# A change to a kernel

A Trainium2 kernel in Tile for eight cores. Each change is traced through the code before it is run; then its result is given, and at the end why.

## The inputs

From the reference program:

~~~python
kernel_name = 'mk_decoder_postln_d1_seqx_r4_7e9924'
~~~

The reference program's inputs, by name, type and shape, before any split over the cores:

~~~text
x: bfloat16 [4, 1024, 256]
ctx_1024: bfloat16 [4, 77, 256]
L0_attn_w_q: bfloat16 [256, 256]
L0_attn_w_k: bfloat16 [256, 256]
L0_attn_w_v: bfloat16 [256, 256]
L0_attn_w_o: bfloat16 [256, 256]
L0_xattn_Wq: bfloat16 [256, 256]
L0_xattn_bq: bfloat16 [256]
L0_xattn_Wk: bfloat16 [256, 256]
L0_xattn_bk: bfloat16 [256]
L0_xattn_Wv: bfloat16 [256, 256]
L0_xattn_bv: bfloat16 [256]
L0_ffn_gate_w: bfloat16 [256, 8]
L0_ffn_gate_b: bfloat16 [8]
L0_ffn_w1: bfloat16 [8, 256, 1024]
L0_ffn_b1: bfloat16 [8, 1024]
L0_ffn_w2: bfloat16 [8, 1024, 256]
L0_ffn_b2: bfloat16 [8, 256]
~~~

## The kernel

This version passes the check below. Lines that stand in the diff are not repeated here, as marked.

~~~python
import concourse.bass as bass
import concourse.tile as tile
from concourse import mybir
from concourse.masks import make_identity
F32 = mybir.dt.float32
F16 = mybir.dt.float16
BF = mybir.dt.bfloat16
I32 = mybir.dt.int32
ACT = mybir.ActivationFunctionType
ALU = mybir.AluOpType
AX = mybir.AxisListType
ET = mybir.EngineType
B8 = ("core_a", "core_b")
def input_shard_spec():
    return {"x": (B8, None, None), "ctx_1024": (B8, None, None)}
def kernel(tc, ins, outs):
    nc = tc.nc
    V, S, T, G = nc.vector, nc.scalar, nc.tensor, nc.gpsimd
    pid = nc.sync.partition_id()
    half = pid % 2
    cst = tc.alloc_tile_pool(name="cst", bufs=1)
    wk = tc.alloc_tile_pool(name="wk", bufs=2)
    ps = tc.alloc_tile_pool(name="ps", bufs=2, space=bass.MemoryType.PSUM)
    def sb(shape, dt, name):
        return cst.tile(shape, dt, name=name)
    x = ins["x"]
    xs = sb([128, 8, 256], BF, "xs")
    raw = {}
    def ldw(key, nm, eng):
        raw[key] = sb([128, 2, 256], BF, "w_" + key)
        eng.dma_start(out=raw[key][:], in_=ins[nm][:, :].rearrange("(t p) d -> p t d", p=128))
    ldw("q", "L0_attn_w_q", nc.scalar)
    ldw("k", "L0_attn_w_k", nc.scalar)
    nc.sync.dma_start(out=xs[:, 0:4, :], in_=x[0, bass.ds(half * 512, 512), :].rearrange("(p t) d -> p t d", p=128))
    nc.sync.dma_start(out=xs[:, 4:8, :], in_=x[0, bass.ds(512 - half * 512, 512), :].rearrange("(p t) d -> p t d", p=128))
    ldw("v", "L0_attn_w_v", nc.sync)
    ldw("o", "L0_attn_w_o", nc.sync)
    ctx = sb([77, 256], BF, "ctx")
    nc.sync.dma_start(out=ctx[:], in_=ins["ctx_1024"][0])
    for nm in ("Wq", "Wk", "Wv"):
        ldw("c" + nm, "L0_xattn_" + nm, nc.sync)
    bq = sb([128, 2, 1], BF, "bq")
    bk = sb([128, 2, 1], BF, "bk")
    bv = sb([1, 256], BF, "bv")
    gw = sb([128, 2, 8], BF, "gw")
    gb = sb([1, 8], BF, "gb")
    b2 = sb([8, 256], BF, "b2")
    w1 = sb([128, 8, 2, 1024], BF, "w1")
    w2 = sb([128, 8, 8, 256], BF, "w2")
    b1z = sb([128, 1024], BF, "b1z")
    sel = sb([128, 8, 256], BF, "sel")
    with nc.allow_non_contiguous_dma(reason="small"):
        nc.sync.dma_start(out=bq[:], in_=ins["L0_xattn_bq"][:].rearrange("(t p o) -> p t o", p=128, o=1))
        nc.sync.dma_start(out=bk[:], in_=ins["L0_xattn_bk"][:].rearrange("(t p o) -> p t o", p=128, o=1))
    nc.sync.dma_start(out=bv[:], in_=ins["L0_xattn_bv"][:].rearrange("(o d) -> o d", o=1))
    nc.sync.dma_start(out=gw[:], in_=ins["L0_ffn_gate_w"][:, :].rearrange("(t p) e -> p t e", p=128))
    nc.sync.dma_start(out=gb[:], in_=ins["L0_ffn_gate_b"][:].rearrange("(o d) -> o d", o=1))
    nc.sync.dma_start(out=b2[:], in_=ins["L0_ffn_b2"][:, :])
    idb = sb([128, 128], BF, "idb")
    make_identity(nc, idb[:])
    KT = sb([128, 4, 1024], F16, "KT")
    Qz = sb([128, 4, 2, 512], F16, "Qz")
    VA = sb([128, 8, 16, 32], F16, "VA")
    G.memset(VA[:].rearrange("p a b c -> p (a b c)").bitcast(F32), 0.0)
    G.memset(VA[:, :, :, 16:17], 1.0)
    mk = sb([128, 2], F32, "mk")
    for a in range(2):
        for r in range(4):
            V.memset(mk[32 * r:32 * r + 32, a:a + 1], 1.0 if r % 2 == a else 0.0)
    wT = {}
    for nm in ("q", "k"):
        wT[nm] = sb([128, 2, 16, 32], BF, "wT_" + nm)
        V.memset(wT[nm][:].rearrange("p a b c -> p (a b c)").bitcast(F32), 0.0)
    for nm in ("v", "cWq"):
        wT[nm] = sb([128, 2, 256], BF, "wT_" + nm)
    wo = sb([128, 2, 16, 32], BF, "wo")
    woT = sb([128, 4, 256], BF, "woT")
    blk = sb([128, 128], F32, "blk")
    V.memset(blk[:], 0.0)
    for j in range(4):
        V.memset(blk[32 * j:32 * j + 32, 32 * j + 16:32 * j + 17], 1.0)
    ones = sb([1, 128], BF, "ones")
    V.memset(ones[:], 1.0)
    one16 = sb([128, 1], F32, "one16")
    V.tensor_reduce(one16[:], idb[:, 16:128:32], axis=AX.X, op=ALU.add)
    onesb = sb([128, 128], BF, "onesb")
    V.memset(onesb[:], 1.0)
    mhalf = sb([128, 2], F32, "mhalf")
    V.memset(mhalf[:], -0.5)
    def ms(shape, dt, name):
        return ps.tile(shape, dt, name=name, tag="ms")
    xT = sb([128, 2, 1024], BF, "xT")
    def xt(c, pro=False):
        p = ps.tile([128, 2, 4, 2, 128], BF, name="tpx", tag="sc") if pro else None
        for dh in range(2):
            q = p[:, dh, :, 0] if pro else ms([128, 4, 128], BF, "tpx")[:]
            for t in range(4):
                T.transpose(q[:, t, :], xs[:, 4 * c + t, dh * 128:(dh + 1) * 128], idb[:])
            o = xT[:, dh, c * 512:(c + 1) * 512].rearrange("p (t f) -> p t f", t=4)
            if dh == 0 or not pro:
                V.tensor_copy(o, q)
            else:
                S.activation(o, q, ACT.Copy)
    def wt(key):
        p = ms([128, 2, 2, 128], BF, "tpw")
        for dh in range(2):
            for ot in range(2):
                T.transpose(p[:, dh, ot, :], raw[key][:, ot, dh * 128:(dh + 1) * 128], idb[:])
        if key == "q":
            S.activation(wT[key][:, :, :, 0:16], p[:].rearrange("p a o (h d) -> p a (o h) d", d=16), ACT.Copy)
        elif key == "k":
            V.tensor_copy(wT[key][:, :, :, 0:16], p[:].rearrange("p a o (h d) -> p a (o h) d", d=16))
        else:
            V.tensor_copy(wT[key][:], p[:].rearrange("p a o d -> p a (o d)"))
    ksum = sb([128, 4], F32, "ksum")
    def wg(nm, g, dh):
        return wT[nm][:, dh, 4 * g:4 * g + 4, :].rearrange("p h d -> p (h d)")
    def proj_k(g, c, act=False):
        kp = ps.tile([128, 512], F32, name="kp", tag="avB", bufs=1) if act else ms([128, 512], F32, "kp")
        for dh in range(2):
            T.matmul(kp[:], lhsT=wg("k", g, dh), rhs=xT[:, dh, c * 512:(c + 1) * 512], start=dh == 0, stop=dh == 1)
        if c == 0:
            V.tensor_reduce(ksum[:, g:g + 1], kp[:, 0:256], axis=AX.X, op=ALU.add, apply_absolute_value=True)
        if act:
            S.activation(KT[:, g, c * 512:(c + 1) * 512], kp[:], ACT.Identity, bias=one16[:])
        else:
            V.tensor_scalar(KT[:, g, c * 512:(c + 1) * 512], kp[:], one16[:], None, op0=ALU.add)
    qps = {}
    def proj_q1(g, act=False):
        qp = ps.tile([128, 512], F32, name="qp", tag="avA", bufs=1) if act else ms([128, 512], F32, "qp")
        for dh in range(2):
            T.matmul(qp[:], lhsT=wg("q", g, dh), rhs=xT[:, dh, 0:512], start=dh == 0, stop=False, skip_group_check=True)
        aq = wk.tile([128, 512], F16, name="aq")
        if act:
            S.activation(aq[:], qp[:], ACT.Abs)
        else:
            V.tensor_copy(aq[:], qp[:])
            aqi = aq[:].bitcast(mybir.dt.uint16)
            V.tensor_single_scalar(aqi, aqi, 0x7FFF, op=ALU.bitwise_and)
        qps[g] = qp, aq
    def proj_q2(g, act=False):
        qp, aq = qps.pop(g)
        bl = wk.tile([128, 128], F16, name="bl")
        V.tensor_scalar(bl[:], blk[:], ksum[:, g:g + 1], -2.0 / 256.0, op0=ALU.mult, op1=ALU.mult)
        T.matmul(qp[:], lhsT=bl[:], rhs=aq[:], start=False, stop=True, skip_group_check=True)
        if act:
            for cs in (slice(0, 256), slice(256, 512)):
                V.tensor_scalar(Qz[:, g, 0, cs], qp[:, cs], mk[:, 0:1], None, op0=ALU.mult)
                S.activation(Qz[:, g, 1, cs], qp[:, cs], ACT.Copy, scale=mk[:, 1:2])
        else:
            qt = wk.tile([128, 512], F16, name="qt")
            V.tensor_copy(qt[:], qp[:])
            V.tensor_scalar(Qz[:, g, 0, :], qt[:], mk[:, 0:1], None, op0=ALU.mult)
            V.tensor_scalar(Qz[:, g, 1, :], qt[:], mk[:, 1:2], None, op0=ALU.mult)
    def proj_v(kt):
        vp = ms([128, 2, 256], F32, "vp")
        for k2 in range(2):
            for dh in range(2):
                T.matmul(vp[:, k2, :], lhsT=xT[:, dh, (kt + k2) * 128:(kt + k2 + 1) * 128], rhs=wT["v"][:, dh, :],
                         start=dh == 0, stop=dh == 1)
        V.tensor_copy(VA[:, kt:kt + 2, :, 0:16], vp[:].rearrange("p k (h d) -> p k h d", d=16))
    ctxT = sb([128, 2, 77], BF, "ctxT")
    bkf = sb([128, 2, 1], F32, "bkf")
    K2T = sb([128, 2, 77], F16, "K2T")
    V2 = sb([77, 256], F16, "V2")
    GT = sb([128, 2, 77], F16, "GT")
    gbr = sb([1, 77], F16, "gbr")
    idh = sb([128, 128], F16, "idh")
    iotaf = sb([128, 128], F32, "iotaf")
    iob = sb([128, 128], BF, "iob")
    pidx = sb([128, 1], F32, "pidx")
    triu = sb([128, 128], BF, "triu")
    yb = [sb([128, 2, 2, 128], BF, "yb%d" % i) for i in range(2)]
    def late_consts():
        V.tensor_copy(idh[:], idb[:])
        G.iota(iotaf[:], [[1, 128]], base=0, channel_multiplier=0, allow_small_or_imprecise_dtypes=True)
        G.iota(pidx[:], [[0, 1]], base=0, channel_multiplier=1, allow_small_or_imprecise_dtypes=True)
        G.tensor_copy(iob[:], iotaf[:])
        V.tensor_scalar(triu[:], iotaf[:], pidx[:], None, op0=ALU.is_gt)
        G.memset(b1z[:], 0.0)
        nc.sync.dma_start(out=b1z[0:8, :], in_=ins["L0_ffn_b1"][:, :])
        for i in range(2):
            G.memset(yb[i][:].rearrange("p a t s -> p (a t s)"), 0.0)
        G.tensor_copy(sel[:], idb[:, 0:8].unsqueeze(2).broadcast_to([128, 8, 256]))
        G.tensor_copy(bkf[:], bk[:])
    def out_weights():
        G.memset(wo[:].rearrange("p a b c -> p (a b c)").bitcast(F32), 0.0)
        G.tensor_copy(wo[:, :, :, 0:16], raw["o"][:].rearrange("p t (h d) -> p t h d", d=16))
        yield
        for ot in range(2):
            p = ms([128, 4, 128], BF, "tpo")
            for g in range(4):
                T.transpose(p[:, g, :], wo[:, ot, 4 * g:4 * g + 4, :].rearrange("p h d -> p (h d)"), idb[:])
            V.tensor_copy(woT[:, :, ot * 128:(ot + 1) * 128], p[:])
            yield
    def context():
        wt("cWq")
        p = ms([128, 2, 128], BF, "tpc")
        for dh in range(2):
            T.transpose(p[:, dh, 0:77], ctx[:, dh * 128:(dh + 1) * 128], idb[:77, :77])
        V.tensor_copy(ctxT[:], p[:, :, 0:77])
        yield
        p = ms([128, 2, 77], F32, "k2p")
        for oh in range(2):
            for dh in range(2):
                T.matmul(p[:, oh, :], lhsT=raw["cWk"][:, dh, oh * 128:(oh + 1) * 128], rhs=ctxT[:, dh, :],
                         start=dh == 0, stop=dh == 1)
        for oh in range(2):
            V.tensor_scalar(K2T[:, oh, :], p[:, oh, :], bkf[:, oh, :], None, op0=ALU.add)
        yield
        p = ms([77, 256], F32, "v2p")
        for dh in range(2):
            T.matmul(p[:], lhsT=ctxT[:, dh, :], rhs=raw["cWv"][:, dh, :], start=dh == 0, stop=False)
        T.matmul(p[:], lhsT=ones[:, :77], rhs=bv[:], start=False, stop=True)
        V.tensor_copy(V2[:], p[:])
        yield
        p = ms([128, 2, 77], F32, "gp")
        for dh in range(2):
            for oh in range(2):
                T.matmul(p[:, dh, :], lhsT=wT["cWq"][:, oh, dh * 128:(dh + 1) * 128], rhs=K2T[:, oh, :],
                         start=oh == 0, stop=oh == 1)
        V.tensor_copy(GT[:], p[:])
        p = ms([1, 77], F32, "gbp")
        for oh in range(2):
# ... lines 225 to 232 stand in the diff
        def run_av(q):
            c, g, i, P = q
            q0, nq = CH[c]
            nk = 256 // nq
            if i == 0:
                cur["av"] = [ps.tile([128, nq], F32, name="av%d" % r, tag="av" + "AB"[r], bufs=1) for r in range(2)]
            av = cur["av"]
            for k in range(nk):
                kt = nk * i + k
                for j in range(4):
                    for r in range(2):
                        T.matmul(av[r][32 * j:32 * j + 32, :], lhsT=VA[64 * r:64 * r + 64, kt, 4 * g + j, :],
                                 rhs=P[64 * r:64 * r + 64, j // 2, k, j % 2, :], start=kt == 0, stop=kt == 7,
                                 skip_group_check=True, tile_position=(64 * r, 32 * j))
            if kt == 7:
                s = wk.tile([128, nq], F32, name="avs")
                V.tensor_copy(s[:], av[0][:])
# ... lines 250 to 258 stand in the diff
            for g in range(4):
                for i in range(8 // nk):
                    sc = ps.tile([128, 2, nk, 2, nq], F32, name="sc", tag="sc")
                    for k in range(nk):
                        kt = nk * i + k
                        for cc in range(4):
                            for r in range(2):
                                T.matmul(sc[32 * cc:32 * cc + 32, r, k],
                                         lhsT=KT[64 * r:64 * r + 64, g, kt * 128 + 32 * cc:kt * 128 + 32 * cc + 32],
                                         rhs=Qz[64 * r:64 * r + 64, g, :, q0:q0 + nq], start=True, stop=True,
                                         skip_group_check=True, tile_position=(64 * r, 32 * cc))
# ... lines 270 to 368 stand in the diff
        cnt = wk.tile([1, 8], F32, name="cnt")
# ... lines 370 to 438 stand in the diff
                else:
                    V.tensor_copy(o, i)
# ... lines 441 to 589 stand in the diff
                                           repeat="R p f -> S p R f")
# ... lines 591 to 598 stand in the diff
        xt(0, True)
        proj_q1(0, True)
# ... lines 601 to 630 stand in the diff
~~~

## The check

Each version is built for the chip and then run in the instruction-level simulator with its race detector on. The run must end, and the outputs must be finite and agree with the reference within bounds. A version can fail by a data race, a semaphore race, a deadlock, NaN or inf, wrong values, a read of memory that it has not written, or a refusal by the build. The simulator fills memory that was never written with NaN and refuses most reads of bytes that still belong to an earlier tile. Tile gives a tile its slot at its first write; tiles of one tag take their slots in the order in which the code first writes them, while other ready work may be reordered; a deadlock over slots is found when the kernel is built. The race detector takes semaphore waits and drains, with what follows from them, as order. Queue order serves between TensorE's matmuls and transposes, except in the row-tile case below; on another engine it does not order a compute instruction's write after an earlier compute instruction's read, whatever the distance. It also counts as data races, when nothing orders them, two engines on one PSUM bank and 32-partition quadrant, reads included; two matmuls from different row tiles of one tiling mode into one bank and quadrant; and two Pool instructions in which different Q7 cores both read or both write the same 16 partitions, the cores being counted from each operand's start partition. A wait on an engine's compute instruction covers its earlier compute instructions. Most reads of SBUF or PSUM bytes last written under another tensor's name are refused, padding included.

## Change 1, to the kernel above

~~~diff
--- before.py
+++ after.py
@@ -225,8 +225,9 @@
             T.matmul(p[:], lhsT=bq[:, oh, :], rhs=K2T[:, oh, :], start=oh == 0, stop=oh == 1)
         V.tensor_copy(gbr[:], p[:])
         yield
-    CH = [(0, 256), (256, 256)]
+    CH = [(0, 256), (256, 128), (384, 128)]
     AO = sb([128, 4, 512], F16, "AO")
+    RL = sb([128, 4, 16], F32, "RL")
     def attention():
         pend = []
         cur = {}
@@ -250,9 +251,9 @@
                 V.tensor_tensor(s[:], s[:], av[1][:], op=ALU.add)
                 lb = wk.tile([128, nq], F32, name="avl")
                 V.transpose(lb[:], s[:])
-                rr = wk.tile([128, nq // 32, 1], F32, name="rr")
-                V.reciprocal(rr[:, :, 0], lb[:, 16::32])
-                V.transpose(lb[:], rr[:].broadcast_to([128, nq // 32, 32]))
+                rr = RL[:, g, q0 // 32:(q0 + nq) // 32]
+                V.reciprocal(rr, lb[:, 16::32])
+                V.transpose(lb[:], rr.unsqueeze(2).broadcast_to([128, nq // 32, 32]))
                 G.tensor_tensor(AO[:, g, q0:q0 + nq], s[:], lb[:], op=ALU.mult)
         for c, (q0, nq) in enumerate(CH):
             nk = 256 // nq
@@ -270,99 +271,103 @@
                     P = wk.tile([128, 2, nk, 2, nq], BF, name="P", bufs=3)
                     S.activation(P[:], sc[:], ACT.Exp, scale=0.25)
                     pend.append((c, g, i, P))
+                    ended = None
                     if len(pend) > 2:
-                        run_av(pend.pop(0))
-                    yield
-        while pend:
-            run_av(pend.pop(0))
-        yield
-    x2s = [sb([128, 2, 256], F16, "x2s%d" % c) for c in range(2)]
-    res = [sb([128, 2, 256], BF, "res%d" % c) for c in range(2)]
-    def norm(y3, nm, dst):
-        mv = wk.tile([128, 2, 2], F32, name="mv" + nm)
-        for t in range(2):
+                        q = pend.pop(0)
+                        run_av(q)
+                        if q[1] == 3 and (q[2] + 1) * (256 // CH[q[0]][1]) == 8:
+                            ended = q[0]
+                    yield ended
+        for q in pend:
+            run_av(q)
+        yield len(CH) - 1
+    x2s = [sb([128, n // 128, 256], F16, "x2s%d" % c) for c, (_, n) in enumerate(CH)]
+    res = [sb([128, n // 128, 256], BF, "res%d" % c) for c, (_, n) in enumerate(CH)]
+    def norm(nt, y3, nm, dst):
+        mv = wk.tile([128, nt, 2], F32, name="mv" + nm)
+        for t in range(nt):
             st = wk.tile([128, 6], F32, name="st" + nm)
             V.bn_stats(st[:], y3[:, t, :])
             V.bn_aggr(mv[:, t, :], st[:])
-        ve = wk.tile([128, 2], F32, name="ve" + nm)
+        ve = wk.tile([128, nt], F32, name="ve" + nm)
         V.tensor_scalar_add(ve[:], mv[:, :, 1], 1e-5)
-        rs = wk.tile([128, 2], F32, name="rs" + nm)
-        G.tensor_tensor(rs[:], ve[:], mhalf[:], op=ALU.pow)
-        for t in range(2):
+        rs = wk.tile([128, nt], F32, name="rs" + nm)
+        G.tensor_tensor(rs[:], ve[:], mhalf[:, 0:nt], op=ALU.pow)
+        for t in range(nt):
             V.tensor_scalar(dst[:, t, :], y3[:, t, :], mv[:, t, 0:1], rs[:, t:t + 1], op0=ALU.subtract, op1=ALU.mult)
-    def transp(src, dst):
-        p = ms([128, 2, 2, 128], F16, "tpa")
-        for dh in range(2):
-            for t in range(2):
+    def transp(nt, src, dst):
+        p = ms([128, 2, nt, 128], F16, "tpa")
+        for dh in range(2):
+            for t in range(nt):
                 T.transpose(p[:, dh, t, :], src[:, t, dh * 128:(dh + 1) * 128], idh[:])
         V.tensor_copy(dst[:], p[:].rearrange("p a t f -> p a (t f)"))
     st = {}
     def chain(c):
-        cs = slice(2 * c, 2 * c + 2)
-        p = ms([128, 2, 256], F32, "op")
-        q0 = CH[c][0]
-        for t in range(2):
+        q0, nq = CH[c]
+        nt = nq // 128
+        t0 = q0 // 128
+        k = 0.55 + 0.225 * nt
+        p = ms([128, nt, 256], F32, "op")
+        for t in range(nt):
             for g in range(4):
                 T.matmul(p[:, t, :], lhsT=AO[:, g, q0 + t * 128:q0 + (t + 1) * 128], rhs=woT[:, g, :],
                          start=g == 0, stop=g == 3)
-        y = wk.tile([128, 2, 256], F32, name="y", tag="y", bufs=1)
-        V.tensor_tensor(y[:], p[:], xs[:, cs, :], op=ALU.add)
-        x1h = wk.tile([128, 2, 256], F16, name="x1h")
-        norm(y, "1", x1h)
-        yield
-        yield
-        x1T = wk.tile([128, 2, 256], F16, name="x1T")
-        transp(x1h, x1T)
-        yield
-        sp = ms([128, 2, 77], F32, "sp")
-        for t in range(2):
+        y = wk.tile([128, nt, 256], F32, name="y", tag="y", bufs=1)
+        V.tensor_tensor(y[:], p[:], xs[:, t0:t0 + nt, :], op=ALU.add)
+        x1h = wk.tile([128, nt, 256], F16, name="x1h")
+        norm(nt, y, "1", x1h)
+        yield 0.25 * nt, 4.3 * k
+        x1T = wk.tile([128, 2, nq], F16, name="x1T")
+        transp(nt, x1h, x1T)
+        yield 0.15 * nt, 0.9
+        sp = ms([128, nt, 77], F32, "sp")
+        for t in range(nt):
             for dh in range(2):
                 T.matmul(sp[:, t, :], lhsT=x1T[:, dh, t * 128:(t + 1) * 128], rhs=GT[:, dh, :], start=dh == 0, stop=False)
             T.matmul(sp[:, t, :], lhsT=ones[:], rhs=gbr[:], start=False, stop=True)
-        mx = wk.tile([128, 2], F32, name="mx")
+        mx = wk.tile([128, nt], F32, name="mx")
         V.tensor_reduce(mx[:], sp[:], axis=AX.X, op=ALU.max)
-        nm = wk.tile([128, 2], F32, name="nm")
+        nm = wk.tile([128, nt], F32, name="nm")
         V.tensor_scalar_mul(nm[:], mx[:], -1.0 / 16.0)
-        A = wk.tile([128, 2, 77], F16, name="A")
-        sm = wk.tile([128, 2], F32, name="sm")
-        for t in range(2):
+        A = wk.tile([128, nt, 77], F16, name="A")
+        sm = wk.tile([128, nt], F32, name="sm")
+        for t in range(nt):
             S.activation(A[:, t, :], sp[:, t, :], ACT.Exp, bias=nm[:, t:t + 1], scale=1.0 / 16.0, accum_out=sm[:, t:t + 1])
-        rc = wk.tile([128, 2], F32, name="rc")
+        rc = wk.tile([128, nt], F32, name="rc")
         V.reciprocal(rc[:], sm[:])
-        yield
-        p = ms([77, 2, 128], F16, "tA")
-        for t in range(2):
+        yield 0.13 * nt, 1.4 if fast[0] else 2.0
+        p = ms([77, nt, 128], F16, "tA")
+        for t in range(nt):
             T.transpose(p[:, t, :], A[:, t, :], idh[:])
-        AT = wk.tile([77, 2, 128], F16, name="AT")
+        AT = wk.tile([77, nt, 128], F16, name="AT")
         V.tensor_copy(AT[:], p[:])
-        yield
-        p = ms([128, 2, 256], F32, "xp")
-        for t in range(2):
+        yield 0.07 * nt, 0.8
+        p = ms([128, nt, 256], F32, "xp")
+        for t in range(nt):
             T.matmul(p[:, t, :], lhsT=AT[:, t, :], rhs=V2[:], start=True, stop=True)
-        y2 = wk.tile([128, 2, 256], F32, name="y2", tag="y", bufs=1)
-        for t in range(2):
+        y2 = wk.tile([128, nt, 256], F32, name="y2", tag="y", bufs=1)
+        for t in range(nt):
             V.scalar_tensor_tensor(y2[:, t, :], p[:, t, :], rc[:, t:t + 1], x1h[:, t, :], op0=ALU.mult, op1=ALU.add)
         x2h = x2s[c]
-        norm(y2, "2", x2h)
-        yield
-        yield
-        x2T = wk.tile([128, 2, 256], F16, name="x2T")
-        transp(x2h, x2T)
-        yield
-        lp = ms([128, 2, 8], F32, "lp")
-        for t in range(2):
+        norm(nt, y2, "2", x2h)
+        yield 0.13 * nt, 4.3 * k
+        x2T = wk.tile([128, 2, nq], F16, name="x2T")
+        transp(nt, x2h, x2T)
+        yield 0.15 * nt, 0.9
+        lp = ms([128, nt, 8], F32, "lp")
+        for t in range(nt):
             for dh in range(2):
                 T.matmul(lp[:, t, :], lhsT=x2T[:, dh, t * 128:(t + 1) * 128], rhs=gw[:, dh, :], start=dh == 0, stop=False)
             T.matmul(lp[:, t, :], lhsT=ones[:], rhs=gb[:], start=False, stop=True)
-        lg = wk.tile([128, 2, 8], F32, name="lg")
+        lg = wk.tile([128, nt, 8], F32, name="lg")
         V.tensor_copy(lg[:], lp[:])
-        m8 = wk.tile([128, 2, 8], F32, name="m8")
-        for t in range(2):
+        m8 = wk.tile([128, nt, 8], F32, name="m8")
+        for t in range(nt):
             V.max(m8[:, t, :], lg[:, t, :])
-        mask = wk.tile([128, 2, 8], BF, name="mask")
-        V.tensor_tensor(mask[:], lg[:], m8[:, :, 1:2].broadcast_to([128, 2, 8]), op=ALU.is_ge)
-        yield
-        pc = ms([128, 2, 2, 8], F32, "pc")
+        mask = wk.tile([128, nt, 8], BF, name="mask")
+        V.tensor_tensor(mask[:], lg[:], m8[:, :, 1:2].broadcast_to([128, nt, 8]), op=ALU.is_ge)
+        yield 0.12 * nt, 1.1
+        pc = ms([128, 2, nt, 8], F32, "pc")
         mf = mask[:].rearrange("p t e -> p (t e)")
         T.matmul(pc[:, 0].rearrange("p t e -> p (t e)"), lhsT=triu[:], rhs=mf, start=True, stop=True)
         T.matmul(pc[:, 1].rearrange("p t e -> p (t e)"), lhsT=onesb[:], rhs=mf, start=True, stop=True)
@@ -370,69 +375,64 @@
         V.tensor_reduce(cnt[:], pc[0:1, 1].rearrange("p t e -> p e t"), axis=AX.X, op=ALU.max)
         cnti = wk.tile([1, 8], I32, name="cnti")
         V.tensor_single_scalar(cnti[:], cnt[:], 1.0, op=ALU.max)
-        pos = wk.tile([128, 2, 8], F32, name="pos")
+        pos = wk.tile([128, nt, 8], F32, name="pos")
         V.scalar_tensor_tensor(pos[:], pc[:, 0], 1.0, mask[:], op0=ALU.add, op1=ALU.mult)
         V.tensor_scalar_add(pos[:], pos[:], -1.0)
-        OH = wk.tile([128, 2, 8, 128], BF, name="OH", bufs=1)
-        for e in range(2):
-            for t in range(2):
+        OH = wk.tile([128, nt, 8, 128], BF, name="OH", bufs=1)
+        for e in range(8):
+            for t in range(nt):
                 V.tensor_scalar(OH[:, t, e, :], iob[:], pos[:, t, e:e + 1], None, op0=ALU.is_equal)
-        lm = wk.tile([128, 2, 8], F32, name="lm")
-        V.tensor_tensor(lm[:], lg[:], m8[:, :, 0:1].broadcast_to([128, 2, 8]), op=ALU.subtract)
-        ex = wk.tile([128, 2, 8], F32, name="ex")
+        lm = wk.tile([128, nt, 8], F32, name="lm")
+        V.tensor_tensor(lm[:], lg[:], m8[:, :, 0:1].broadcast_to([128, nt, 8]), op=ALU.subtract)
+        ex = wk.tile([128, nt, 8], F32, name="ex")
         S.activation(ex[:], lm[:], ACT.Exp)
-        em = wk.tile([128, 2, 8], F32, name="em")
-        V.tensor_tensor(em[:], ex[:], mask[:], op=ALU.mult)
-        es = wk.tile([128, 2], F32, name="es")
-        V.tensor_reduce(es[:], em[:], axis=AX.X, op=ALU.add)
-        er = wk.tile([128, 2, 1], F32, name="er")
-        V.reciprocal(er[:, :, 0], es[:])
-        TW = wk.tile([128, 2, 8, 2], BF, name="TW")
-        V.tensor_tensor(TW[:, :, :, 1], em[:], er[:].broadcast_to([128, 2, 8]), op=ALU.mult)
-        G.tensor_copy(TW[:, :, :, 0], pidx[:].unsqueeze(2).broadcast_to([128, 2, 8]))
-        for e in range(2, 8):
-            for t in range(2):
-                V.tensor_scalar(OH[:, t, e, :], iob[:], pos[:, t, e:e + 1], None, op0=ALU.is_equal)
-        C8 = wk.tile([128, 2, 8], BF, name="C8")
-        V.tensor_copy(C8[:], TW[:, :, :, 1])
-        st[c] = OH, TW, cnti, C8
-        yield
+        st[c] = OH, cnti, mask, ex
+        yield 0.07, 0.5 + 1.3 * nt
     fast = [False]
     ysb = sb([128, 8, 2, 256], BF, "ysb")
     def moe(c):
-        OH, TW, cnti, C8 = st.pop(c)
+        OH, cnti, mask, ex = st.pop(c)
+        nt = CH[c][1] // 128
+        per = 4 // nt
         _, regs = nc.values_load_multi_w_load_instructions(
             cnti[0:1, 0:8], engines=(ET.PE, ET.DVE, ET.Activation), min_val=1, max_val=128,
             skip_runtime_bounds_check_because="counts of 128 tokens clamped to at least 1")
-        base = 16 * c
-        def shapes(eng, spec):
+        def shapes(eng, mults):
             one = eng.to_reg(1)
-            cs_ = {k: eng.to_reg(k) for k in sorted({m for _, m in spec} - {1} | {128})}
+            consts = {k: eng.to_reg(k) for k in sorted({m for m in mults if m > 1} | {128})}
+            spec = [(regs[e], m) for e in range(8) for m in mults]
             handles = []
             for q in range(0, len(spec), 4):
                 part = spec[q:q + 4]
-                rg = [eng.shape_register(base + q + i) for i in range(len(part))]
-                eng.move_shape(rg, [[(one, n), (cs_[128], cs_[m]) if m > 1 else (one, one), (one, one), (one, one)]
+                rg = [eng.shape_register(16 * (c % 2) + q + i) for i in range(len(part))]
+                eng.move_shape(rg, [[(one, n), (consts[128], consts[m]) if m > 1 else (one, one), (one, one), (one, one)]
                                     for n, m in part])
                 handles += rg
-            return handles
-        hT = shapes(T, [(regs[e], m) for e in range(8) for m in (2, 1)])
-        hV = shapes(V, [(regs[e], m) for e in range(8) for m in (4, 8)])
-        hS = shapes(S, [(regs[e], m) for e in range(8) for m in (4, 8)])
-        tw = ms([128, 2, 8, 2], F32, "twp")
-        for t in range(2):
-            for e in range(8):
-                T.matmul(tw[:, t, e, :], lhsT=OH[:, t, e, :], rhs=TW[:, t, e, :], start=True, stop=True)
-        tws = wk.tile([128, 2, 8, 2], F32, name="tws")
-        V.tensor_copy(tws[:], tw[:])
-        CT = wk.tile([128, 2, 8, 128], BF, name="CT", bufs=1)
-        xgs, hh, yts, acc = {}, {}, {}, []
-        def ev(e, on_act, out, in_, relu=False, wide=0):
+            return {(e, m): handles[len(mults) * e + i] for e in range(8) for i, m in enumerate(mults)}
+        hT = shapes(T, sorted({1, nt}))
+        hV = shapes(V, [2 * nt, 8] if nt == 2 or fast[0] else [2, 4])
+        hS = shapes(S, [2 * nt, 8]) if nt == 2 or fast[0] else None
+        em = wk.tile([128, nt, 8], F32, name="em")
+        V.tensor_tensor(em[:], ex[:], mask[:], op=ALU.mult)
+        es = wk.tile([128, nt], F32, name="es")
+        V.tensor_reduce(es[:], em[:], axis=AX.X, op=ALU.add)
+        er = wk.tile([128, nt, 1], F32, name="er")
+        V.reciprocal(er[:, :, 0], es[:])
+        TW = wk.tile([128, nt, 8, 2], BF, name="TW")
+        V.tensor_tensor(TW[:, :, :, 1], em[:], er[:].broadcast_to([128, nt, 8]), op=ALU.mult)
+        G.tensor_copy(TW[:, :, :, 0], pidx[:].unsqueeze(2).broadcast_to([128, nt, 8]))
+        C8 = wk.tile([128, nt, 8], BF, name="C8")
+        V.tensor_copy(C8[:], TW[:, :, :, 1])
+        tws = wk.tile([128, nt, 8, 2], F32, name="tws")
+        CT = wk.tile([128, nt, 8, 128], BF, name="CT", bufs=1)
+        c8s = wk.tile([8, nt, 128], BF, name="c8s")
+        xgs, hh, yts, acc, todo = {}, {}, {}, [], []
+        def ev(e, on_act, m, out, in_, relu=False):
             if on_act and fast[0]:
-                r = hS[2 * e + wide]
+                r = hS[e, m]
                 S.activation(out.shape_from_register(r), in_.shape_from_register(r), ACT.Relu if relu else ACT.Copy)
             else:
-                r = hV[2 * e + wide]
+                r = hV[e, m]
                 o, i = out.shape_from_register(r), in_.shape_from_register(r)
                 if relu:
                     V.tensor_scalar(o, i, 0.0, None, op0=ALU.max)
@@ -441,149 +441,162 @@
         def flat(a):
             return a.rearrange("p a t s -> p (a t) s")
         def gather(e):
-            xg = ms([128, 2, 2, 128], F32, "xg")
-            r1 = hT[2 * e + 1]
+            xg = ms([128, 2, nt, 128], F32, "xg")
+            r1 = hT[e, 1]
             for dh in range(2):
-                for t in range(2):
+                for t in range(nt):
                     T.matmul(xg[:, dh, t, :].shape_from_register(r1), lhsT=x2s[c][:, t, dh * 128:(dh + 1) * 128],
                              rhs=OH[:, t, e, :].shape_from_register(r1), start=True, stop=True)
-            xgs[e] = wk.tile([128, 2, 2, 128], BF, name="xgs")
-            ev(e, False, flat(xgs[e][:]), flat(xg[:]))
-        def up(e, part):
-            if part == 0:
-                hh[e] = wk.tile([128, 8, 2, 128], BF, name="h")
-            r2 = hT[2 * e]
-            wide = fast[0]
-            if wide:
-                hw = ps.tile([128, 4, 2, 128], F32, name="hw", tag="sc")
-            for f in range(4):
-                fc = 4 * part + f
-                if wide:
-                    hp = hw[:, f]
-                else:
-                    if f % 2 == 0:
-                        hw = ms([128, 2, 2, 128], F32, "hp")
-                    hp = hw[:, f % 2]
+            xgs[e] = wk.tile([128, 2, nt, 128], BF, name="xgs")
+            ev(e, False, 2 * nt, flat(xgs[e][:]), flat(xg[:]))
+        def up_bank(e, hw, f0, n):
+            r2 = hT[e, nt]
+            for f in range(n):
+                fc = f0 + f
                 for dh in range(2):
-                    T.matmul(hp.shape_from_register(r2), lhsT=w1[:, e, dh, fc * 128:(fc + 1) * 128],
-                             rhs=xgs[e][:, dh].shape_from_register(r2), start=dh == 0, stop=False)
-                T.matmul(hp.shape_from_register(r2), lhsT=b1z[:, fc * 128:(fc + 1) * 128],
-                         rhs=sel[:, e].rearrange("p (t s) -> p t s", t=2).shape_from_register(r2), start=False, stop=True)
-                if not wide and f % 2 == 1:
-                    ev(e, False, flat(hh[e][:, fc - 1:fc + 1]), flat(hw[:]), True)
-            if wide:
-                ev(e, part == 1, flat(hh[e][:, 4 * part:4 * part + 4]), flat(hw[:]), True, 1)
+                    T.matmul(hw[:, f].shape_from_register(r2) if nt == 2 else hw[:, f, 0].shape_from_register(r2),
+                             lhsT=w1[:, e, dh, fc * 128:(fc + 1) * 128],
+                             rhs=(xgs[e][:, dh] if nt == 2 else xgs[e][:, dh, 0]).shape_from_register(r2),
+                             start=dh == 0, stop=False)
+                se = sel[:, e, 0:nt * 128].rearrange("p (t s) -> p t s", t=nt)
+                T.matmul(hw[:, f].shape_from_register(r2) if nt == 2 else hw[:, f, 0].shape_from_register(r2),
+                         lhsT=b1z[:, fc * 128:(fc + 1) * 128],
+                         rhs=(se if nt == 2 else se[:, 0]).shape_from_register(r2), start=False, stop=True)
+        def up(e):
+            hh[e] = wk.tile([128, 8, nt, 128], BF, name="h")
+            if fast[0]:
+                n = 2 * per
+                for i in range(8 // n):
+                    hw = ps.tile([128, n, nt, 128], F32, name="hw", tag="sc")
+                    up_bank(e, hw, n * i, n)
+                    ev(e, (e + i) % 2 == 1 if nt == 1 else i == 1, 8, flat(hh[e][:, n * i:n * i + n]), flat(hw[:]), True)
+                    yield
+            else:
+                for i in range(8 // per):
+                    hw = ms([128, per, nt, 128], F32, "hp")
+                    up_bank(e, hw, per * i, per)
+                    ev(e, False, 4, flat(hh[e][:, per * i:per * i + per]), flat(hw[:]), True)
+                    if i % 2 == 1:
+                        yield
         def down(e):
-            r2 = hT[2 * e]
-            yT = ms([128, 2, 2, 128], F32, "yT")
+            r2 = hT[e, nt]
+            yT = ms([128, 2, nt, 128], F32, "yT")
             for q in range(2):
                 for dh in range(2):
                     for fc in range(4 * q, 4 * q + 4):
-                        T.matmul(yT[:, dh].shape_from_register(r2), lhsT=w2[:, e, fc, dh * 128:(dh + 1) * 128],
-                                 rhs=hh[e][:, fc].shape_from_register(r2), start=q == 0 and dh == 0 and fc == 0,
-                                 stop=q == 1 and fc == 7, skip_group_check=True)
+                        T.matmul((yT[:, dh] if nt == 2 else yT[:, dh, 0]).shape_from_register(r2),
+                                 lhsT=w2[:, e, fc, dh * 128:(dh + 1) * 128],
+                                 rhs=(hh[e][:, fc] if nt == 2 else hh[e][:, fc, 0]).shape_from_register(r2),
+                                 start=q == 0 and dh == 0 and fc == 0, stop=q == 1 and fc == 7, skip_group_check=True)
             yts[e] = yb[e % 2]
-            ev(e, True, flat(yts[e][:]), flat(yT[:]))
-            for t in range(2):
-                V.tensor_scalar(CT[:, t, e, :], iob[:], tws[:, t, e, 0:1], tws[:, t, e, 1:2], op0=ALU.is_equal, op1=ALU.mult)
+            ev(e, True, 2 * nt, flat(yts[e][:, :, 0:nt]), flat(yT[:]))
+        def weights(e):
+            for t in range(nt):
+                G.tensor_scalar(CT[:, t, e, :], iob[:], tws[:, t, e, 0:1], tws[:, t, e, 1:2], op0=ALU.is_equal, op1=ALU.mult)
         def turn(e):
-            yp = (ps.tile([128, 2, 256], BF, name="yp", tag="avB", bufs=1) if fast[0] else ms([128, 2, 256], BF, "yp"))
-            for t in range(2):
+            yp = (ps.tile([128, nt, 256], BF, name="yp", tag="avB", bufs=1) if fast[0] else ms([128, nt, 256], BF, "yp"))
+            for t in range(nt):
                 for dh in range(2):
                     T.transpose(yp[:, t, dh * 128:(dh + 1) * 128], yts[e][:, dh, t, :], idb[:])
             if fast[0]:
-                S.activation(ysb[:, e], yp[:], ACT.Copy)
+                S.activation(ysb[:, e, 0:nt], yp[:], ACT.Copy)
             else:
-                V.tensor_copy(ysb[:, e], yp[:])
-        todo = []
-        def scatter():
-            if not fast[0]:
-                return
+                V.tensor_copy(ysb[:, e, 0:nt], yp[:])
+            todo.append(e)
+        def scatter(limit):
             if not acc:
-                p = ms([8, 2, 128], BF, "c8t")
-                for t in range(2):
-                    T.transpose(p[:, t, :], C8[:, t, :], idb[:])
-                c8s = wk.tile([8, 2, 128], BF, name="c8s")
-                V.tensor_copy(c8s[:], p[:])
-                acc.append(ps.tile([128, 2, 256], F32, name="acc", tag="avA", bufs=1))
-                for t in range(2):
+                acc.append(ps.tile([128, nt, 256], F32, name="acc", tag="avA", bufs=1) if fast[0]
+                           else ms([128, nt, 256], F32, "acc"))
+                for t in range(nt):
                     T.matmul(acc[0][:, t, :], lhsT=c8s[:, t, :], rhs=b2[:], start=t == 0, stop=False, skip_group_check=True)
-            while todo:
+            for _ in range(min(limit, len(todo))):
                 e = todo.pop(0)
-                for t in range(2):
+                for t in range(nt):
                     T.matmul(acc[0][:, t, :], lhsT=CT[:, t, e, :], rhs=ysb[:, e, t, :], start=False, stop=True,
                              skip_group_check=True)
         gather(0)
-        yield
+        yield 0.1, 0.5
+        tw = ms([128, nt, 8, 2], F32, "twp")
+        for t in range(nt):
+            for e in range(8):
+                T.matmul(tw[:, t, e, :], lhsT=OH[:, t, e, :], rhs=TW[:, t, e, :], start=True, stop=True)
+        V.tensor_copy(tws[:], tw[:])
+        p = ms([8, nt, 128], BF, "c8t")
+        for t in range(nt):
+            T.transpose(p[:, t, :], C8[:, t, :], idb[:])
+        V.tensor_copy(c8s[:], p[:])
+        yield 0.25 * nt, 0.3
+        u = 0.3 + 0.12 * nt
         for e in range(8):
-            up(e, 0)
-            if e > 0:
-                turn(e - 1)
-            yield
-            up(e, 1)
-            if e > 0:
-                todo.append(e - 1)
-                scatter()
+            for i, _ in enumerate(up(e)):
+                if i == 0:
+                    if e > 0:
+                        turn(e - 1)
+                    weights(e)
+                    if nt == 2:
+                        yield u, 0.1
             if e < 7:
                 gather(e + 1)
-            yield
+            if fast[0] and e > 0:
+                scatter(8)
+            yield u, 0.2
             down(e)
-            yield
+            yield u, 0.2
         turn(7)
-        todo.append(7)
-        scatter()
-        y3 = wk.tile([128, 2, 256], F32, name="y3", tag="y", bufs=1)
+        while todo:
+            yield 0.3, 0.3
+            scatter(2)
+        y3 = wk.tile([128, nt, 256], F32, name="y3", tag="y", bufs=1)
         V.tensor_tensor(y3[:], acc[0][:], x2s[c][:], op=ALU.add)
-        norm(y3, "3", res[c])
-        yield
-    def run(g):
-        for _ in g:
-            pass
+        norm(nt, y3, "3", res[c])
+        share(c)
     def load_moe():
         for e in range(8):
             nc.sync.dma_start(out=w1[:, e], in_=ins["L0_ffn_w1"][e].rearrange("(t p) f -> p t f", p=128))
             nc.sync.dma_start(out=w2[:, e], in_=ins["L0_ffn_w2"][e].rearrange("(t p) d -> p t d", p=128))
     def side_a():
         proj_v(0)
-        yield
+        yield 0.3, 0.9
         xt(1)
-        yield
+        yield 0.3, 0.9
         proj_k(0, 1)
-        yield
+        yield 0.3, 0.9
         proj_v(2)
-        yield
+        yield 0.3, 0.9
         proj_q1(1)
-        yield
+        yield 0.3, 0.9
         proj_v(4)
-        yield
+        yield 0.3, 0.9
         proj_k(1, 0)
-        yield
+        yield 0.3, 0.9
         proj_q2(1)
         proj_v(6)
-        yield
+        yield 0.3, 0.9
         late_consts()
-        yield
+        yield 0.0, 0.9
         proj_k(1, 1)
-        yield
+        yield 0.3, 0.9
         ow = out_weights()
         for g in (2, 3):
             proj_q1(g)
-            yield
+            yield 0.3, 0.9
             proj_k(g, 0)
-            yield
+            yield 0.3, 0.9
             proj_q2(g)
-            yield
+            yield 0.3, 0.9
             proj_k(g, 1)
-            yield
-            yield
+            yield 0.3, 1.9
             next(ow, None)
             next(ow, None)
-            yield
-        yield from ow
-        yield from context()
-    load_moe()
-    every = [sb([128, 8, 512], BF, "every%d" % c) for c in range(2)]
+            yield 0.3, 1.0
+        for _ in ow:
+            yield 0.3, 0.9
+        for _ in context():
+            yield 0.3, 0.9
+    every = [sb([128, 8, 2 * n], BF, "every%d" % c) for c, (_, n) in enumerate(CH)]
     def share(c):
+        nt = CH[c][1] // 128
+        t0 = CH[c][0] // 128
         with tc.collective(replica_groups=[list(range(8))], shared_outs=[every[c][:]], sems=1) as cc:
             (recv,) = cc.sems
             cc.remote_dma_broadcast_einops(every[c][:], res[c][:].rearrange("p t d -> p (t d)"), remote_sem=recv,
@@ -591,8 +604,9 @@
             cc.wait_inc(recv, 16, acquire=[every[c][:]])
         of = outs[0][:, :, :].rearrange("b (h p t) d -> p (b h) t d", p=128, h=2)
         for r in range(0, 8, 4):
-            nc.sync.dma_start(out=of[:, r:r + 4, 2 * c:2 * c + 2, :],
-                              in_=every[c][:, r:r + 4, :].rearrange("p r (t d) -> p r t d", t=2))
+            nc.sync.dma_start(out=of[:, r:r + 4, t0:t0 + nt, :],
+                              in_=every[c][:, r:r + 4, :].rearrange("p r (t d) -> p r t d", t=nt))
+    load_moe()
     with tc.manual_schedule(engines={ET.PE, ET.Activation, ET.DVE}):
         wt("q")
         wt("k")
@@ -601,30 +615,48 @@
         proj_k(0, 0, True)
         wt("v")
         proj_q2(0, True)
-        att = attention()
-        a, b = side_a(), None
-        for step in range(65):
-            next(att)
-            if step < 34:
-                next(a, None)
-            elif step < 50:
-                if b is None:
-                    run(a)
-                    b = chain(0)
-                next(b, None)
+        now = [0.0]
+        live = []
+        def start(key, gen, lag=0.0):
+            live.append([key, gen, now[0] + lag])
+            live.sort(key=lambda s: s[0])
+        def eligible():
+            moes = [s for s in live if s[0][0] == 2][:1]
+            return [s for s in live if s[0][0] != 2] + moes
+        def step():
+            for s in eligible():
+                if s[2] <= now[0]:
+                    got = next(s[1], None)
+                    if got is None:
+                        live.remove(s)
+                        if s[0][0] == 1:
+                            start((2, s[0][1]), moe(s[0][1]))
+                        return 0.0
+                    s[2] = now[0] + got[0] + got[1]
+                    return got[0]
+            return None
+        start((0, 0), side_a())
+        for ended in attention():
+            if ended is not None:
+                start((1, ended), chain(ended), 2.6 if ended < 2 else 1.5)
+            used = 0.0
+            for _ in range(3):
+                got = step()
+                if got is None:
+                    break
+                used += got
+                if got > 0.0:
+                    break
+            now[0] += max(0.96, 0.42 + (0.19 if used else 0.0) + used)
+        fast[0] = True
+        for _ in range(1000):
+            if not live:
+                break
+            used = step()
+            if used is None:
+                now[0] = max(now[0], min(s[2] for s in eligible()))
             else:
-                if step == 50:
-                    run(b)
-                    b = moe(0)
-                next(b)
-        fast[0] = True
-        a = chain(1)
-        while True:
-            x1_, x2_ = next(a, "end"), next(b, "end")
-            if x1_ == "end" and x2_ == "end":
-                break
-        share(0)
-        run(moe(1))
-        share(1)
+                now[0] += used
+        assert not live
     for p_ in (ps, wk, cst):
         p_.release()
~~~

### Trace

1. Hunks in the diff's order.
 - `CH` becomes (0,256), (256,128), (384,128). `RL` [128,4,16] F32 is new in SBUF and replaces `rr`.
 - `attention` yields `ended`.
 - `norm`, `transp` and `chain` take `nt`. They yield pairs (cost, lag).
 - `OH` (tag OH, `bufs=1`) is now filled for all eight experts inside `chain`.
 - `moe`: shape registers use base `16 * (c % 2)`. `up` is a generator, `acc` may come from `ms`, `weights` moves to Pool, and `share(c)` is called at the end.
 - `side_a` yields pairs. `every` and `share` are sized by chunk.
 - The fixed 65-step driver becomes a simulated clock, `now`, with a priority list `live`.

2. PSUM of the smaller chunks. `sc` [128,2,nk,2,nq] is 4096 bytes per partition for nq=256, nk=1 and for nq=128, nk=2. Index `r` steps 512 fp32, one bank, in both cases. The row tiles `r` therefore stay in separate banks. Each write has `start=True` and nothing accumulates across `k`. In `run_av`, `kt == 0` occurs once per chunk and group. This closes.

3. `RL`: does the transpose read bytes nobody wrote? `V.reciprocal(rr, lb[:, 16::32])` writes nq//32 columns at q0//32. That is 0..7, 8..11 and 12..15, which fits the 16. The next line reads the same slice. Closed by that reciprocal.

4. `ended`. Iterations n=0..31 belong to chunk 0, 32..47 to chunk 1, 48..63 to chunk 2, and n=64 is the tail. `pend` pops item n-2, so item 31 goes at n=33 (`ended`=0) and item 47 at n=49 (`ended`=1: i=3, (3+1)*2=8). The tail yields 2. Each chain starts once.

5. The clock, first trips. Does `side_a` still run ahead of attention?
 - n=0, now=0: `proj_v(0)`, then `yield 0.3, 0.9` sets `s[2]`=1.2. `now` grows by max(0.96, 0.42+0.19+0.3)=0.96.
 - n=1, now=0.96: 1.2 is not due, so `step` gives None.
 - n=2, now=1.92: `xt(1)`, next due at 3.12.
 - n=3, now=2.88: nothing.
 - n=4, now=3.84: attention's body is emitted first, then `proj_k(0, 1)`.

 So a side step comes only at every second iteration, where the old loop did one each.

6. Consequence at n=4. Here i=4 and kt=4, so the score matmul reads `KT[64*r:64*r+64, 0, 512:640]`. The prologue's `proj_k(0, 0, True)` wrote only columns 0..511. Columns 512..1023 come from `proj_k(0, 1)`, emitted after this read. `KT` has no memset in the printed lines, so these bytes are unwritten. Likewise g=1 begins at n=8, while `proj_q2(1)` is side call 8, at n=14, so `Qz[:, 1]` is unwritten too. This is a real fault, met when the program runs.

7. `side_a` has 24 yields.
 - Calls 1..8 fall at n=0..14, `late_consts` at n=16 and `proj_k(1, 1)` at n=17.
 - The g=2 block runs over n=19..28 and the g=3 block over n=30..39. `context` runs from n=41 to about n=47.
 - `chain(0)` is started at n=33 (now=31.68) and is due at 34.28. The side step takes n=36, so the chain's first step is at n=37.
 - That step reads `woT` columns 128..255, which `out_weights` writes only at n=39. This is the same kind of fault.

8. `OH` has one slot; do lifetimes overlap? Its readers are in `moe(c)`: the `tw` matmuls and `gather(e)`, the last being `gather(7)` during e=6.
 - `chain(0)` after its first step at about 35.5 has delays 4.8+1.2+2.26+0.94+4.56+1.2+1.34+3.17=19.5. With rounding to iterations, `moe(0)` begins no earlier than about now=55, probably nearer 59.
 - `gather(7)` follows two opening yields, three per expert for e=0..5 and one in e=6, about the 22nd resume. Each advances `now` by about 1.15 under attention (0.61+0.54), or about 0.7 once fast. That places it past 70.

9. `chain(1)` starts at n=49, now about 48, with lag 2.6. Its delays before the `OH` step, with nt=1 and k=0.775, are 3.58+1.05+2.13+0.87+3.46+1.05+1.22=13.4. With rounding the `OH` step falls at about 64 to 68. Its key (1,1) sorts before (2,0), so it goes first when due. The `V.tensor_scalar(OH[:, t, e, :], ...)` of `chain(1)` is thus emitted before `gather(7)` of `moe(0)`.

10. What does that write wait for? Chunk 0's tile must be released, which needs `gather(7)` on PE. PE reaches it only after earlier experts, whose `xg` slots and `hw` tiles are emptied by `ev` on V. Those `ev` calls, emitted later, stand behind the `OH` write on V, since `tc.manual_schedule(engines={ET.PE, ET.Activation, ET.DVE})` covers V and PE. V waits on PE and PE waits on V: a cycle. The old code had `chain(1)` reach `OH` at its tenth resume after 15 steps of `moe(0)`, by when `gather(7)` (step 21) was out.

11. Does the finding depend on the approximate times? `chain(2)` begins after the tail with lag 1.5 and reaches `OH` roughly 14 units later, ahead of `moe(1)` by priority. `eligible` holds `moe(1)` until all of `moe(0)` is done, and `gather(7)` of `moe(1)` lies further still. So `OH` of chunk 2 is asked for while chunk 1's still has unissued readers. The same cycle forms a second time without the first.

12. Remaining places. `hS = None` with nt=1 would break if `fast` flipped inside `moe(1)`, but `moe(1)` starts only after `moe(0)`, which is still running when attention ends, so `fast` is already True. For the same reason `acc` is taken from `avA`, not `ms`. Registers alternate 0 and 16 while the MoEs run one after another. The Pool `weights` operands are all SBUF. `CT` has one slot but serves successive MoEs. No fault here.

13. Weighing. Two faults stand: the slot cycle on `OH`, and reads ahead of their writers, those of `KT`, `Qz` and `woT` among them. The slot cycle is found while the kernel is being built, before any simulation, so it ranks first. The unwritten reads would come next. The forecast is a deadlock over the single `OH` slot.

Verdict before the run: it deadlocks (chance of passing: 4 in 100).

### Result

The version deadlocked.

~~~text
concourse.bass_interp.DeadlockException: Deadlock detected!
Tile OH_2726 (needed by I-2727, InstTensorScalarPtr from kernel.py::384) is waiting for a slot of tag 'OH' (without tag= or offset=, a tile's tag is its name) of pool 'wk' (bufs=1); all of that tag's slots are held by OH_2184.
If the tiles on a line above must be live at the same time, raise bufs= for their tag or give some of them another tag.
Core 0, ins I-2728, InstTensorScalarPtr from kernel.py::384 deadlocked waiting for instruction I-2727, InstTensorScalarPtr from kernel.py::384 to start in instruction I-2728
Core 0, ins I-2729, InstTensorScalarPtr from kernel.py::384 deadlocked waiting for instruction I-2728, InstTensorScalarPtr from kernel.py::384 to start in instruction I-2729
Core 0, ins I-2736, InstTensorTensor from kernel.py::386 deadlocked waiting for instruction I-2734, InstTensorScalarPtr from kernel.py::384 to start in instruction I-2736
Core 0, ins I-2738, InstActivation from kernel.py::388 deadlocked waiting for instruction I-2736, InstTensorTensor from kernel.py::386 to complete in instruction I-2738
Core 0, ins I-2753, InstTensorScalarPtr fr
~~~

## Trying a fix

Steps 9 and 10 found the cycle. `OH_2184` holds the only slot. I-2727 to I-2734, ahead of I-2736, are eight writes, so `nt` is 1 and the waiter likely `chain(1)`. The patch passes `pos` and builds `OH` in `moe`. Steps 5 to 7 found the late `side_a`, mended too.

~~~diff
--- before.py
+++ after.py
@@ -379,18 +379,14 @@
         V.scalar_tensor_tensor(pos[:], pc[:, 0], 1.0, mask[:], op0=ALU.add, op1=ALU.mult)
         V.tensor_scalar_add(pos[:], pos[:], -1.0)
-        OH = wk.tile([128, nt, 8, 128], BF, name="OH", bufs=1)
-        for e in range(8):
-            for t in range(nt):
-                V.tensor_scalar(OH[:, t, e, :], iob[:], pos[:, t, e:e + 1], None, op0=ALU.is_equal)
         lm = wk.tile([128, nt, 8], F32, name="lm")
         V.tensor_tensor(lm[:], lg[:], m8[:, :, 0:1].broadcast_to([128, nt, 8]), op=ALU.subtract)
         ex = wk.tile([128, nt, 8], F32, name="ex")
         S.activation(ex[:], lm[:], ACT.Exp)
-        st[c] = OH, cnti, mask, ex
+        st[c] = pos, cnti, mask, ex
         yield 0.07, 0.5 + 1.3 * nt
     fast = [False]
     ysb = sb([128, 8, 2, 256], BF, "ysb")
     def moe(c):
-        OH, cnti, mask, ex = st.pop(c)
+        pos, cnti, mask, ex = st.pop(c)
         nt = CH[c][1] // 128
         per = 4 // nt
@@ -413,4 +409,8 @@
         hV = shapes(V, [2 * nt, 8] if nt == 2 or fast[0] else [2, 4])
         hS = shapes(S, [2 * nt, 8]) if nt == 2 or fast[0] else None
+        OH = wk.tile([128, nt, 8, 128], BF, name="OH", bufs=1)
+        for e in range(8):
+            for t in range(nt):
+                V.tensor_scalar(OH[:, t, e, :], iob[:], pos[:, t, e:e + 1], None, op0=ALU.is_equal)
         em = wk.tile([128, nt, 8], F32, name="em")
         V.tensor_tensor(em[:], ex[:], mask[:], op=ALU.mult)
@@ -633,5 +633,5 @@
                             start((2, s[0][1]), moe(s[0][1]))
                         return 0.0
-                    s[2] = now[0] + got[0] + got[1]
+                    s[2] = now[0] + got[1] + (got[0] if s[0][0] else 0.0)
                     return got[0]
             return None
~~~

The MoEs run one after another, so every reader of the old `OH` is emitted before the next is written, and no SBUF is added. `pos` has two slots; chunk 2's comes after `moe(0)` has begun. A side lag of 0.9 lies below 0.96: `proj_k(0, 1)` falls at n=2, `proj_q2(1)` at n=7, `woT` is complete at n=22 and `context` at n=27. The risk left is in the three-chunk collectives and the Pool `weights`. Chance of passing: 77 in 100.

The patched version stopped with an error in the simulator.

~~~text
concourse.bass_interp.WorkerFailure: Worker process crashed during simulation: 1 (exit code 1), 2 (exit code 1), 3 (exit code 1), 4 (exit code 1), 5 (exit code 1), 6 (exit code 1), 7 (exit code 1), 8 (exit code 1)
Worker 1 raised AssertionError: Activation shape register 16 selects elements outside the declared operand yb0_194: register dims [step, num] outermost first [[128, 2], [1, 46]] vs declared free dims [[256, 2], [1, 128]]; first stray element offsets [128, 129, 130, 131]
(The other workers' errors are in this exception's `raised`, and on stderr.)
~~~

### A second try, on top of the first

The first fault is gone: the build passed and the simulator ran into `moe(1)`; this one was hidden. Base `16 * (c % 2)` makes Activation's register 16 the one for expert 0 and mult 2. `shapes` gives it step 128, count 2, then 46 tokens. In `down`, change 1 hands `ev` the slice `yts[e][:, :, 0:nt]` of `yb0`; with `nt` 1 its two `dh` rows lie 256 apart, so the second register row starts at element 128, outside the slice. With `nt` 2 the rows are contiguous. `xgs`, `h`, `xg` and `hw` are sized by `nt`, so their rows keep step 128. A repair can pack the rows in `yb`. A register step of 256 would not suit PSUM's packed `yT`. `turn` has to read the same layout.

~~~diff
--- before.py
+++ after.py
@@ -489,6 +489,6 @@
                                  rhs=(hh[e][:, fc] if nt == 2 else hh[e][:, fc, 0]).shape_from_register(r2),
                                  start=q == 0 and dh == 0 and fc == 0, stop=q == 1 and fc == 7, skip_group_check=True)
-            yts[e] = yb[e % 2]
-            ev(e, True, 2 * nt, flat(yts[e][:, :, 0:nt]), flat(yT[:]))
+            yts[e] = flat(yb[e % 2][:])
+            ev(e, True, 2 * nt, yts[e][:, 0:2 * nt], flat(yT[:]))
         def weights(e):
             for t in range(nt):
@@ -498,5 +498,5 @@
             for t in range(nt):
                 for dh in range(2):
-                    T.transpose(yp[:, t, dh * 128:(dh + 1) * 128], yts[e][:, dh, t, :], idb[:])
+                    T.transpose(yp[:, t, dh * 128:(dh + 1) * 128], yts[e][:, nt * dh + t, :], idb[:])
             if fast[0]:
                 S.activation(ysb[:, e, 0:nt], yp[:], ACT.Copy)
~~~

Viewed flat, `yb` has four blocks of 128. Slice 0:2 with `nt` 1 and 0:4 with `nt` 2 both step 128, as the registers do, and `turn` reads block `nt * dh + t`. Columns past the count hold zeros or earlier finite values, and `CT` is zero there. No space is added. What remains is what the assertion may still hide: a race or a wrong value in the later chunks and in the three collectives. Chance of passing: 82 in 100.

The patched version passed the check.

The check passed with both patches, so `OH` built in `moe`, the `side_a` line and packed `yb` rows suffice together. It was not run on a chip, and the `side_a` line was not tested alone. The patch cures both faults, giving up the `OH` writes inside `chain`, which could overlap an earlier `moe`. An `OH` slot for each chunk would remove the slot cycle too, for more SBUF.

## Why change 1 failed

The deciding rule, given with the check, is that a tile gets its slot at its first write. That `tc.manual_schedule` keeps V and PE in emitted order is read from its `engines=` argument; the messages show it for the writes on V, each waiting for the one before to start. Before the change the order of steps protected the one slot: `chain(1)` reached `OH` after 24 steps of `moe(0)`, and `gather(7)` was at step 21.

The second fault has its own rule, shown by the assertion: a shape register carries steps as well as counts, and both must fit the declared operand. Before the change the `yb` operand that `ev` shaped was the whole tile, whose rows are packed.

On a chip. The build stops while the instructions are being ordered, so no program exists and nothing reaches a chip.

The trace in hindsight. The forecast was right. Steps 8 to 10 decided it. Recounting gives their figures: delays of 19.47 and 13.36, resume 22, and the old step 21.

Step 5 overreaches with "a side step comes only at every second iteration": the steps at n=16 and n=17 are adjacent, and the gap from n=25 to n=28 is three. Step 1's "now filled for all eight experts" is no change: the old `chain` also filled all eight, in two loops. Step 1 also says that `norm`, `transp` and `chain` take `nt` and yield pairs. `chain` still takes `c` and derives `nt`, and of the three only `chain` yields. Step 10 has every `hw` tile emptied on V, but once `fast` is set the second `hw` tile of each expert of `moe(0)` is emptied by `S.activation`; the `xg` slots and the first `hw` tile still close the cycle.

Step 12 ends with "No fault here", yet it did not compare the register steps with the slice of `yb`, where the first patched run stopped.

The early reads of `KT`, `Qz` and `woT` (steps 6 and 7) follow from the code but were not run. Steps 6 and 13 leave out `VA`: `run_av` for kt=2 is emitted at n=4 and `proj_v(2)` only at n=6, so it would read the zeros of the memset. The patched version has none of these early reads. Step 11's chunk 1 and 2 cycle was not run either.

To carry over. When a fixed interleaving of generators becomes a priority schedule under `tc.manual_schedule`, recompute for each tag whether the last reader of the tile that gives up its slot is emitted before the first write of the tile that takes it. If it is not, and that reader depends on work behind the waiting write in the same queue, the build deadlocks. Also check that each producer is still emitted before its first consumer. When a tile size becomes variable, compare the steps in each shape register with the steps of every operand that uses it.
